# Attention context product computed with queries on partitions: probability buffer relaid with zero gaps, band and global outputs normalised straight from PSUM or the accumulator, transposes removed

A Trainium2 kernel in raw Bass for eight cores, reviewed for correctness before it was run.

## The reference

~~~python
import numpy as np
import jax
import jax.numpy as jnp
def _softmax(x, axis=-1):
    return jax.nn.softmax(x, axis=axis)
def _gelu(x):
    return jax.nn.gelu(x, approximate=True)
def _silu(x):
    return jax.nn.silu(x)
def _sigmoid(x):
    return jax.nn.sigmoid(x)
def _layernorm(x, axis=-1, eps=1e-5):
    m = jnp.mean(x, axis=axis, keepdims=True)
    v = jnp.var(x, axis=axis, keepdims=True)
    return (x - m) / jnp.sqrt(v + eps)
def _scatter_add(tgt, idx, src, axis=0):
    return tgt.at[idx].add(src)
def _segment_sum(src, seg, n):
    return jax.ops.segment_sum(src, seg, n)
kernel_name = 'mk_sandwich_d1_jaxref_1024_ff3187'
def setup_inputs(seed: int = 0):
    np.random.seed(seed)
    _w = jnp.asarray
    def _L0_attn_setup():
        import jax, jax.numpy as jnp
        import numpy as np
        B, S, H, HS, BLK = (4, 4096, 16, 1024, 64)
        D = HS // H
        key = jax.random.key(seed)
        ks = jax.random.split(key, 7)
        s = np.float32(1.0 / np.sqrt(HS))
        return {'hidden_states': jax.random.normal(ks[0], (B, S, HS), jnp.float32), 'Wq': jax.random.normal(ks[1], (HS, HS), jnp.float32) * s, 'bq': jax.random.normal(ks[2], (HS,), jnp.float32) * s, 'Wk': jax.random.normal(ks[3], (HS, HS), jnp.float32) * s, 'bk': jax.random.normal(ks[4], (HS,), jnp.float32) * s, 'Wv': jax.random.normal(ks[5], (HS, HS), jnp.float32) * s, 'bv': jax.random.normal(ks[6], (HS,), jnp.float32) * s}
    _L0_attn_in = _L0_attn_setup()
    def _L0_ffn_setup():
        import jax, jax.numpy as jnp
        import numpy as np
        DIM = 1024
        HIDDEN = 3072
        SCALE = 1.0 / 127.0
        def _dequant(w_int, dtype):
            return w_int.astype(dtype) * jnp.asarray(SCALE, dtype)
        key = jax.random.key(seed)
        k_x, k_g, k_u, k_d = jax.random.split(key, 4)
        x = jax.random.normal(k_x, (4, 2048, DIM), dtype=jnp.float32)
        w_gate = jax.random.randint(k_g, (HIDDEN, DIM), -127, 128, dtype=jnp.int32)
        w_up = jax.random.randint(k_u, (HIDDEN, DIM), -127, 128, dtype=jnp.int32)
        w_down = jax.random.randint(k_d, (DIM, HIDDEN), -127, 128, dtype=jnp.int32)
        return {'x': x, 'w_gate': w_gate, 'w_up': w_up, 'w_down': w_down}
    _L0_ffn_in = _L0_ffn_setup()
    _d = {
        "L0_attn_hidden_states": _L0_attn_in["hidden_states"],
        "L0_attn_Wq": _L0_attn_in["Wq"],
        "L0_attn_bq": _L0_attn_in["bq"],
        "L0_attn_Wk": _L0_attn_in["Wk"],
        "L0_attn_bk": _L0_attn_in["bk"],
        "L0_attn_Wv": _L0_attn_in["Wv"],
        "L0_attn_bv": _L0_attn_in["bv"],
        "L0_ffn_w_gate": _L0_ffn_in["w_gate"],
        "L0_ffn_w_up": _L0_ffn_in["w_up"],
        "L0_ffn_w_down": _L0_ffn_in["w_down"],
    }
    _x0 = _d["L0_attn_hidden_states"]
    _d["L0_attn_hidden_states"] = jax.random.normal(jax.random.fold_in(jax.random.key(seed), 1), (8, 4096, 1024), dtype=_x0.dtype)
    del _x0
    return _d
def reference(L0_attn_hidden_states, L0_attn_Wq, L0_attn_bq, L0_attn_Wk, L0_attn_bk, L0_attn_Wv, L0_attn_bv, L0_ffn_w_gate, L0_ffn_w_up, L0_ffn_w_down):
    def _L0_attn_ref(hidden_states, Wq, bq, Wk, bk, Wv, bv):
        import jax, jax.numpy as jnp
        import numpy as np
        B, S, H, HS, BLK = (4, 4096, 16, 1024, 64)
        D = HS // H
        b, m, _ = hidden_states.shape
        h, d, wm = (H, D, BLK)
        wn = wm
        nb = m // wm
        scale = np.float32(1.0 / np.sqrt(d))
        def heads(x):
            return x.reshape(b, m, h, d).transpose(0, 2, 1, 3)
        q = heads(hidden_states @ Wq.T + bq)
        k = heads(hidden_states @ Wk.T + bk)
        v = heads(hidden_states @ Wv.T + bv)
        qb = q.reshape(b, h, nb, wm, d)
        kb = k.reshape(b, h, nb, wn, d)
        vb = v.reshape(b, h, nb, wn, d)
        def attend(qx, kx, vx):
            scores = jnp.einsum('bhqd,bhkd->bhqk', qx, kx) * scale
            return jnp.einsum('bhqk,bhkd->bhqd', jax.nn.softmax(scores, axis=-1), vx)
        first_ctx = attend(qb[:, :, 0], k, v)[:, :, None]
        k2 = jnp.concatenate([kb[:, :, 0], kb[:, :, 1], kb[:, :, 2], kb[:, :, -1]], axis=2)
        v2 = jnp.concatenate([vb[:, :, 0], vb[:, :, 1], vb[:, :, 2], vb[:, :, -1]], axis=2)
        second_ctx = attend(qb[:, :, 1], k2, v2)[:, :, None]
        exp_k = jnp.concatenate([kb[:, :, 1:-3], kb[:, :, 2:-2], kb[:, :, 3:-1]], axis=3)
        exp_v = jnp.concatenate([vb[:, :, 1:-3], vb[:, :, 2:-2], vb[:, :, 3:-1]], axis=3)
        mq = qb[:, :, 2:-2]
        inner = jnp.einsum('bhlqd,bhlkd->bhlqk', mq, exp_k) * scale
        first_band = jnp.einsum('bhlqd,bhkd->bhlqk', mq, kb[:, :, 0]) * scale
        last_band = jnp.einsum('bhlqd,bhkd->bhlqk', mq, kb[:, :, -1]) * scale
        band = jnp.concatenate([first_band, inner, last_band], axis=-1)
        aw = jax.nn.softmax(band, axis=-1)
        mid_ctx = jnp.einsum('bhlqk,bhlkd->bhlqd', aw[..., wn:4 * wn], exp_v)
        mid_ctx = mid_ctx + jnp.einsum('bhlqk,bhkd->bhlqd', aw[..., :wn], vb[:, :, 0])
        mid_ctx = mid_ctx + jnp.einsum('bhlqk,bhkd->bhlqd', aw[..., -wn:], vb[:, :, -1])
        k3 = jnp.concatenate([kb[:, :, 0], kb[:, :, -3], kb[:, :, -2], kb[:, :, -1]], axis=2)
        v3 = jnp.concatenate([vb[:, :, 0], vb[:, :, -3], vb[:, :, -2], vb[:, :, -1]], axis=2)
        second_last_ctx = attend(qb[:, :, -2], k3, v3)[:, :, None]
        last_ctx = attend(qb[:, :, -1], k, v)[:, :, None]
        ctx = jnp.concatenate([first_ctx, second_ctx, mid_ctx, second_last_ctx, last_ctx], axis=2)
        return ctx.reshape(b, h, m, d).transpose(0, 2, 1, 3).reshape(b, m, h * d)
    def _L0_ffn_ref(x, w_gate, w_up, w_down):
        import jax, jax.numpy as jnp
        import numpy as np
        DIM = 1024
        HIDDEN = 3072
        SCALE = 1.0 / 127.0
        def _dequant(w_int, dtype):
            return w_int.astype(dtype) * jnp.asarray(SCALE, dtype)
        wg = _dequant(w_gate, x.dtype)
        wu = _dequant(w_up, x.dtype)
        wd = _dequant(w_down, x.dtype)
        gate = jnp.einsum('bsd,hd->bsh', x, wg)
        up = jnp.einsum('bsd,hd->bsh', x, wu)
        h = jax.nn.silu(gate) * up
        return jnp.einsum('bsh,dh->bsd', h, wd)
    x = L0_attn_hidden_states
    x = x + _layernorm(_L0_attn_ref(_layernorm(x, axis=-1), L0_attn_Wq, L0_attn_bq, L0_attn_Wk, L0_attn_bk, L0_attn_Wv, L0_attn_bv), axis=-1)
    x = x + _layernorm(_L0_ffn_ref(_layernorm(x, axis=-1), L0_ffn_w_gate, L0_ffn_w_up, L0_ffn_w_down), axis=-1)
    return x
~~~

## The kernel before

This version passed the check below.

~~~python
import numpy as np
import concourse.bass as bass
import concourse.mybir as mybir
from concourse.bass_utils import run_bass_kernel_spmd
F32 = mybir.dt.float32
BF16 = mybir.dt.bfloat16
I32 = mybir.dt.int32
AF = mybir.ActivationFunctionType
ALU = mybir.AluOpType
S = 4096
DM = 1024
H = 16
FF = 3072
NT = S // 128
NCH = S // 512
NU = 8
NHC = FF // 128
QSCALE = 0.125
DQ = float(np.float32(1.0 / 127.0))
S2 = DQ * DQ
EPS = 1e-5
VW = H * 65
BAND = [(2, 0, 0, 0, 3), (2, 192, 1, 1, 4), (2, 448, -1, 0, 1),
        (3, 0, 2, 3, 4), (3, 256, 3, 5, 3), (3, 448, 4, 7, 1)]
MASKS = [(2, 0, 128, 0), (2, 64, 192, 1), (2, 0, 384, 1), (2, 0, 448, -1),
         (3, 64, 0, 2), (3, 0, 192, 2), (3, 64, 256, 3), (3, 64, 448, 4)]
WQKV, MID, KV, PQ, TOP = 0, 49152, 98304, 147456, 172032
class Eng:
    def __init__(self, e, sem):
        self.e, self.sem, self.n, self.seen = e, sem, 0, {}
    def sig(self, instr):
        instr.then_inc(self.sem, 1)
        self.n += 1
        return self.sem, self.n
    def need(self, *tokens):
        for t in tokens:
            if t is not None and self.seen.get(id(t[0]), 0) < t[1]:
                self.e.wait_ge(t[0], t[1])
                self.seen[id(t[0])] = t[1]
class Dma:
    def __init__(self, nc, name):
        self.sem, self.n = nc.alloc_semaphore(name), 0
    def sig(self, instr):
        instr.then_inc(self.sem, 16)
        self.n += 16
        return self.sem, self.n
def build_nc():
    nc = bass.Bass("TRN2", target_bir_lowering=False)
    def dram_in(name, shape, dtype):
        return nc.dram_tensor(name, shape, dtype, kind="ExternalInput").ap()
    x_in = dram_in("x_in", [S, DM], F32)
    wq_d = dram_in("wq", [NU, 128, 1024], F32)
    wk_d = dram_in("wk", [NU, 128, 1024], F32)
    wv_d = dram_in("wv", [2, 128, 4096], F32)
    bq_d = dram_in("bq", [128, NU], F32)
    bk_d = dram_in("bk", [128, NU], F32)
    bv_d = dram_in("bv", [1, DM], F32)
    wgT_d = dram_in("wgT", [NHC, 128, 1024], I32)
    wuT_d = dram_in("wuT", [NHC, 128, 1024], I32)
    wdT_d = dram_in("wdT", [NHC, 128, 1024], I32)
    out_d = nc.dram_tensor("out", [S, DM], F32, kind="ExternalOutput").ap()
    attn_d = nc.dram_tensor("attn_d", [S, DM], F32, kind="Internal").ap()
    x1_d = nc.dram_tensor("x1_d", [S, DM], F32, kind="Internal").ap()
    wgb_d = nc.dram_tensor("wgb_d", [NHC, 128, 1024], BF16, kind="Internal").ap()
    wub_d = nc.dram_tensor("wub_d", [NHC, 128, 1024], BF16, kind="Internal").ap()
    wdb_d = nc.dram_tensor("wdb_d", [NHC, 128, 1024], BF16, kind="Internal").ap()
    te, dv, ac, po, sy = nc.tensor, nc.vector, nc.scalar, nc.gpsimd, nc.sync
    TE = Eng(te, nc.alloc_semaphore("s_te"))
    DV = Eng(dv, nc.alloc_semaphore("s_dv"))
    AC = Eng(ac, nc.alloc_semaphore("s_ac"))
    PO = Eng(po, nc.alloc_semaphore("s_po"))
    SY = Eng(sy, None)
    base = (nc.sbuf_base + 31) // 32 * 32
    def at(name, off, cols, dtype):
        return nc.alloc_sbuf_tensor_at(name, [128, cols], dtype, offset=base + off)
    wk_sb = at("wk_sb", WQKV, 8192, BF16)
    wv_sb = at("wv_sb", WQKV + 16384, 8192, BF16)
    wq_sb = at("wq_sb", WQKV + 32768, 8192, BF16)
    xTs = [at("xT%d" % i, MID + o, 4096, BF16) for i, o in enumerate((0, 32768, 8192))]
    xst = at("xst", MID + 16384, 3 * DM, F32)
    xn = at("xn", MID + 28672, 2 * DM, BF16)
    bv_rep = at("bv_rep", MID + 40960, DM, F32)
    qg = at("qg", MID + 45056, 1024, BF16)
    kg = at("kg", MID + 47104, 1024, BF16)
    kt = at("kt", KV, 3 * 4096, BF16)
    v_sb = at("v_sb", KV + 24576, 11 * VW, BF16)
    gctx = at("gctx", KV + 16384, 2048, BF16)
    pb = at("pb", PQ, 2 * 4096, BF16)
    qb = at("qb", PQ + 16384, 2 * 512, BF16)
    gacc = at("gacc", TOP + 8192, 2048, F32)
    ctxT = at("ctxT", TOP + 30720, 2048, BF16)
    ast = at("ast", TOP + 34816, 2 * 512, F32)
    wg_sb = at("wg_sb", WQKV, NHC * 1024, BF16)
    wu_sb = at("wu_sb", MID, NHC * 1024, BF16)
    wd_sb = at("wd_sb", KV, NHC * 1024, BF16)
    hsw = at("hsw", PQ, NHC * 512, BF16)
    x2T = at("x2T", TOP, 2 * 4096, BF16)
    xx = at("xx", TOP + 16384, 2 * DM, F32)
    attn = at("attn", TOP + 24576, DM, F32)
    xn2 = at("xn2", TOP + 28672, DM, BF16)
    sgb = at("sgb", TOP + 30720, 2 * 512, BF16)
    x1r = at("x1r", TOP + 34816, DM, F32)
    ident = at("ident_sb", TOP + 38912, 128, BF16)
    small = at("small", TOP + 39168, 160, F32)
    bqs, bk = small[:, 0:8], small[:, 8:16]
    mhalf = small[:, 16:17]
    rzs = small[:, 17:33], small[:, 33:49]
    def st_(k):
        return small[:, 49 + k * 12:61 + k * 12]
    def mv_(k):
        return small[:, 109 + k * 2:111 + k * 2]
    def sc_(k, i):
        return small[:, 119 + k * 4 + i:120 + k * 4 + i]
    ps = nc.alloc_psum_tensor("ps", [128, 8 * 512], F32)
    rot, pc, psS = ps[:, 0:1024], ps[:, 1024:2048], ps[:, 2048:4096]
    gp, upp, yp = ps[:, 0:1024], ps[:, 1024:2048], ps[:, 2048:4096]
    tok = {}
    def stats(k, src, scale):
        st, mv = st_(k), mv_(k)
        dv.bn_stats(st[:, 0:6], src[:, 0:512])
        DV.need(DV.sig(dv.bn_stats(st[:, 6:12], src[:, 512:1024])))
        DV.need(DV.sig(dv.bn_aggr(mv, st)))
        t = DV.sig(dv.tensor_scalar(sc_(k, 0), mv[:, 1:2], scale, EPS, ALU.mult, ALU.add))
        PO.need(t, tok["mhalf"])
        return PO.sig(po.tensor_tensor(sc_(k, 1), sc_(k, 0), mhalf, ALU.pow))
    def normalise(k, out, src):
        return DV.sig(dv.tensor_scalar(out, src, mv_(k)[:, 0:1], sc_(k, 1),
                                       ALU.subtract, ALU.mult))
    d_x = [Dma(nc, "d_x%d" % i) for i in range(6)]
    d_xt = [Dma(nc, "d_xt%d" % i) for i in range(4)]
    d_wk = [Dma(nc, "d_wk%d" % i) for i in range(4)]
    d_wq = [Dma(nc, "d_wq%d" % i) for i in range(4)]
    d_wv = [Dma(nc, "d_wv%d" % i) for i in range(2)]
    d_small, d_pc = Dma(nc, "d_small"), Dma(nc, "d_pc")
    d_bv = Dma(nc, "d_bv")
    d_as = [Dma(nc, "d_as%d" % i) for i in range(2)]
    def x_at(t):
        if t in (3, 4, 5):
            return (xx[:, 0:DM], xx[:, DM:2 * DM], attn[:])[t - 3]
        return xst[:, (t % 3) * DM:(t % 3 + 1) * DM]
    def x_load(t):
        SY.need(tok.get(("xn", t - 6 if t < 9 else t - 3)))
        tok["x", t] = d_x[t if t < 6 else t % 3].sig(sy.dma_start(
            x_at(t), x_in[t * 128:(t + 1) * 128, :]))
    for t in range(6):
        x_load(t)
    tok["mhalf"] = DV.sig(dv.memset(mhalf, -0.5))
    PO.need(PO.sig(po.memset(ident[:], 1.0)))
    tok["id"] = PO.sig(po.affine_select(ident[:], ident[:], [[-1, 128]], ALU.is_equal, 0.0,
                                        base=0, channel_multiplier=1))
    tok["ones"] = PO.sig(po.memset(v_sb[:, 64:11 * VW:65], 1.0))
    def w_load(name, d_w, w_sb, w_d, i):
        tok[name, i] = d_w[i].sig(po.dma_start(
            w_sb[:, i * 2048:(i + 1) * 2048].rearrange("p (u e) -> p u e", u=2),
            w_d[2 * i:2 * i + 2].rearrange("u p e -> p u e")))
    def wk_load(i):
        w_load("wk", d_wk, wk_sb, wk_d, i)
    def wq_load(i):
        w_load("wq", d_wq, wq_sb, wq_d, i)
    def wv_load(n):
        tok["wv", n] = d_wv[n].sig(po.dma_start(wv_sb[:, n * 4096:(n + 1) * 4096], wv_d[n]))
    d_small.sig(ac.dma_start(bqs, bq_d))
    t_small = d_small.sig(ac.dma_start(bk, bk_d))
    tok["bv"] = d_bv.sig(ac.dma_start(bv_rep[:], bv_d.to_broadcast([128, DM])))
    AC.need(tok["mhalf"])
    ac.activation(sc_(0, 3), mhalf, AF.Exp)
    def ln1_a(t):
        DV.need(tok["x", t], tok.get(("xn", t - 2)))
        tok["r0", t] = stats(3 + t % 2, x_at(t), 1.0)
    def ln1_b(t):
        DV.need(tok["r0", t], tok.get(("xTr", t - 2)))
        tok["xn", t] = normalise(3 + t % 2, xn[:, (t % 2) * DM:(t % 2 + 1) * DM], x_at(t))
        if t < 3:
            x_load(t + 6)
        elif 6 <= t < NT - 3:
            x_load(t + 3)
    def xT_tile(t):
        return xTs[t // 4 % 3].rearrange("p (d k) -> p d k", d=8)[
            :, :, t % 4 * 128:(t % 4 + 1) * 128]
    def xT_dma(t):
        SY.need(tok["xn", t], tok.get(("qmm", t // 4 - 3)))
        tok["xT", t] = tok["xTr", t] = d_xt[t % 4].sig(sy.dma_start_transpose(
            xT_tile(t), xn[:, (t % 2) * DM:(t % 2 + 1) * DM]))
    def xT_pe(t):
        bank = psS[:, (t % 4) * 512:(t % 4 + 1) * 512].bitcast(BF16)
        TE.need(tok["xn", t], tok["id"], tok.get(("xT", t - 4)))
        for d in range(8):
            mm = te.transpose(bank[:, d * 128:(d + 1) * 128],
                              xn[:, (t % 2) * DM + d * 128:(t % 2) * DM + (d + 1) * 128], ident[:])
        tok["xTr", t] = t_t = TE.sig(mm)
        AC.need(t_t)
        tok["xT", t] = AC.sig(ac.activation(
            xT_tile(t), bank.rearrange("p (d k) -> p d k", d=8), AF.Identity))
    rot_free, rot_n = [None, None], [0]
    def rot_bank():
        b = rot_n[0] % 2
        rot_n[0] += 1
        TE.need(rot_free[b])
        return b, rot[:, b * 512:(b + 1) * 512]
    def v_slot(t):
        return 10 if t == 0 else (t - 1) % 10
    def xT_sl(c, dc, lo, w):
        return xTs[c % 3][:, dc * 512 + lo:dc * 512 + lo + w]
    def q_buf(c, u):
        o = (c * NU + u) % 2 * 512
        return qb[:, o:o + 512]
    def qk_group(c, u, name, w_sb):
        b, bank = rot_bank()
        TE.need(tok[name, u // 2], *(tok["xT", 4 * c + j] for j in range(4)))
        for dc in range(8):
            mm = te.matmul(bank, w_sb[:, u * 1024 + dc * 128:u * 1024 + (dc + 1) * 128],
                           xT_sl(c, dc, 0, 512), start=(dc == 0), stop=(dc == 7))
        return b, bank, TE.sig(mm)
    def k_group(c, u):
        b, bank, t = qk_group(c, u, "wk", wk_sb)
        AC.need(t, t_small)
        o = (c % 3) * 4096 + u * 512
        if c == 0:
            ac.activation(kg[:, u * 128:(u + 1) * 128], bank[:, 0:128], AF.Identity,
                          bias=bk[:, u:u + 1], scale=1.0)
        rot_free[b] = tok["k", c, u] = AC.sig(ac.activation(
            kt[:, o:o + 512], bank, AF.Identity, bias=bk[:, u:u + 1], scale=1.0))
    def q_group(c, u):
        b, bank, t = qk_group(c, u, "wq", wq_sb)
        tok["qmm", c] = t
        DV.need(t, tok["bqs"])
        if c == 0:
            dv.tensor_scalar(qg[:, u * 128:(u + 1) * 128], bank[:, 0:128],
                             QSCALE, bqs[:, u:u + 1], ALU.mult, ALU.add)
        rot_free[b] = tok["q", c, u] = DV.sig(dv.tensor_scalar(
            q_buf(c, u), bank, QSCALE, bqs[:, u:u + 1],
            ALU.mult, ALU.add))
    def v_group(c, j, n):
        t = 4 * c + j
        b, bank = rot_bank()
        TE.need(tok["wv", n], tok["xT", t])
        for dc in range(8):
            mm = te.matmul(bank, xT_sl(c, dc, j * 128, 128),
                           wv_sb[:, n * 4096 + dc * 512:n * 4096 + (dc + 1) * 512],
                           start=(dc == 0), stop=(dc == 7))
        t_v = TE.sig(mm)
        tok["vmm", c] = t_v
        DV.need(t_v, tok["bv"], tok["ones"])
        o = v_slot(t) * VW + n * 520
        rot_free[b] = tok["v", t, n] = DV.sig(dv.tensor_tensor(
            v_sb[:, o:o + 520].rearrange("p (h e) -> p h e", e=65)[:, :, 0:64],
            bank.rearrange("p (h e) -> p h e", e=64),
            bv_rep[:, n * 512:(n + 1) * 512].rearrange("p (h e) -> p h e", e=64), ALU.add))
    def k_tile(k, u, h):
        if k == 0:
            return kg[h * 64:h * 64 + 64, u * 128:u * 128 + 128]
        o = (k // 4 % 3) * 4096 + u * 512 + (k % 4) * 128
        return kt[h * 64:h * 64 + 64, o:o + 128]
    def v_tile(t, u, h):
        o = v_slot(t) * VW + (2 * u + h) * 65
        return v_sb[:, o:o + 65]
    def p_unit(c, u, i):
        o = ((c * NU + u) % 2 * 4 + i) * 1024
        return pb[:, o:o + 1024].rearrange("p (h e) -> p h e", h=2)
    s_free = [None, None]
    def scores(c, u, i, buf):
        TE.need(s_free[buf], tok["k", c, u], tok["q", c, u], tok["q", 0, u])
        if i == 3 and c + 1 < NCH:
            TE.need(tok["k", c + 1, u])
        sp = psS[:, buf * 1024:(buf + 1) * 1024]
        q = q_buf(c, u)
        if i == 0:
            pieces = [(j * 128, 4 * c + j, qg[:, u * 128:(u + 1) * 128], 128) for j in range(4)]
        elif i == 1:
            pieces = [(0, 0, q, 512)]
        else:
            pieces = [(col, 4 * c + k, q[:, qf * 64:(qf + n) * 64], n * 64)
                      for unit, col, k, qf, n in BAND if unit == i and 0 < 4 * c + k < NT]
        for col, k, qs, w in pieces:
            for h in (0, 1):
                mm = te.matmul(sp[:, h * 512 + col:h * 512 + col + w], k_tile(k, u, h),
                               qs[h * 64:h * 64 + 64, :], start=True, stop=True)
        tok["s", c, u] = t_s = TE.sig(mm)
        AC.need(t_s)
        pu = p_unit(c, u, i)
        lo, hi = min(p[0] for p in pieces), max(p[0] + p[3] for p in pieces)
        s_free[buf] = tok["p", c, u, i] = AC.sig(ac.activation(
            pu[:, :, lo:hi], sp.rearrange("p (h e) -> p h e", h=2)[:, :, lo:hi], AF.Exp))
        for unit, row, col, k in MASKS:
            if unit == i and 0 < 4 * c + k < NT:
                PO.need(tok["p", c, u, i], (PO.sem, PO.n))
                tok["m", c, u] = PO.sig(po.memset(pu[row:row + 64, :, col:col + 64], 0.0))
                PO.need(tok["m", c, u])
    def pv(c, u):
        TE.need(tok.get("ctx"), tok["p", c, u, 1], tok["m", c, u])
        TE.need(*(tok["v", t, u // 4] for t in range(max(4 * c - 1, 0), min(4 * c + 5, NT))),
                tok["v", 0, u // 4])
        for h in (0, 1):
            o = pc[0:65, h * 512:(h + 1) * 512]
            te.matmul(o, v_tile(0, u, h), p_unit(c, u, 1)[:, h, :], start=True, stop=False)
            for unit, col, k, qf, n in BAND:
                if 0 < 4 * c + k < NT:
                    mm = te.matmul(o[:, qf * 64:(qf + n) * 64], v_tile(4 * c + k, u, h),
                                   p_unit(c, u, unit)[:, h, col:col + n * 64], start=False,
                                   stop=(4 * c + k == min(4 * c + 4, NT - 1)))
        t_pv = TE.sig(mm)
        par = (c * NU + u) % 2
        DV.need(t_pv)
        tok["ctx"] = tok["ctxT", c, u] = DV.sig(dv.tensor_copy(
            ctxT[0:65, par * 1024:(par + 1) * 1024], pc[0:65, :]))
    def side_bank(spare):
        if spare is None:
            b, bank = rot_bank()
            return bank, lambda t: rot_free.__setitem__(b, t)
        TE.need(*s_free, tok.get(("spare", spare)))
        return (psS[:, spare * 512:(spare + 1) * 512],
                lambda t: tok.__setitem__(("spare", spare), t))
    def pv_g(c, u, spare=None):
        TE.need(tok["p", c, u, 0])
        bank, free = side_bank(spare)
        for h in (0, 1):
            for j in range(4):
                mm = te.matmul(bank[0:65, h * 128:(h + 1) * 128], v_tile(4 * c + j, u, h),
                               p_unit(c, u, 0)[:, h, j * 128:(j + 1) * 128],
                               start=(j == 0), stop=(j == 3))
        t_g = TE.sig(mm)
        g = gacc[0:65, u * 256:(u + 1) * 256]
        DV.need(t_g, tok.get(("g", c - 1, u)))
        if c == 0:
            ins = dv.tensor_copy(g, bank[0:65, 0:256])
        else:
            ins = dv.tensor_tensor(g, bank[0:65, 0:256], g, ALU.add)
        tok["g", c, u] = DV.sig(ins)
        free(tok["g", c, u])
    as_n = [0]
    def to_tokens(blocks, dst, spare=None):
        TE.need(tok["id"])
        bank, free = side_bank(spare)
        tb = bank.bitcast(BF16)
        n = len(blocks)
        for i, blk in enumerate(blocks):
            mm = te.transpose(tb[:, i * 66:i * 66 + 65], blk, ident[0:65, 0:65])
        t_t = TE.sig(mm)
        par = as_n[0] % 2
        as_n[0] += 1
        rz = rzs[par]
        DV.need(t_t, tok.get(("as", par)), tok.get(("ns", par)))
        t_r = DV.sig(dv.reciprocal(rz[:, 0:n], tb[:, 64:n * 66:66]))
        DV.need(t_r)
        a = ast[:, par * 512:par * 512 + n * 64]
        tok["ns", par] = t_n = DV.sig(dv.tensor_tensor(
            a.rearrange("p (b e) -> p b e", e=64),
            tb[:, 0:n * 66].rearrange("p (b e) -> p b e", e=66)[:, :, 0:64],
            rz[:, 0:n].rearrange("p (b o) -> p b o", o=1).to_broadcast([128, n, 64]), ALU.mult))
        free(t_n)
        SY.need(t_n)
        tok["as", par] = d_as[par].sig(sy.dma_start(
            dst, a.rearrange("p (t e) -> p t e", t=dst.shape[1])))
        tok["T"] = t_t
    def ctx_out(c, u, spare=None):
        par = (c * NU + u) % 2
        TE.need(tok["ctxT", c, u])
        j0 = 1 if c == 0 else 0
        blocks = [ctxT[0:65, par * 1024 + h * 512 + j * 128:par * 1024 + h * 512 + (j + 1) * 128]
                  for j in range(j0, 4) for h in (0, 1)]
        to_tokens(blocks, attn_d.rearrange("(t p) e -> p t e", p=128)[
            :, 4 * c + j0:4 * c + 4, u * 128:(u + 1) * 128], spare)
        tok["attn", c] = (tok["as", 0], tok.get(("as", 1)))
    order = [1, 2, 3, 4, 5, 6, 7, 0]
    tiles = [4 * c + j for c in order for j in range(4)]
    d_at, d_xt2 = Dma(nc, "d_at"), [Dma(nc, "d_xt2%d" % i) for i in range(4)]
    d_xx = [Dma(nc, "d_xx%d" % i) for i in range(2)]
    d_xs = [Dma(nc, "d_xs%d" % i) for i in range(2)]
    def ln_load(i):
        t = tiles[i]
        SY.need(*tok["attn", t // 4])
        SY.need(tok.get(("x1", i - 1)), tok.get(("xfree", i - 2)), tok.get(("x1st", i - 2)))
        tok["at", i] = d_at.sig(sy.dma_start(attn[:], attn_d[t * 128:(t + 1) * 128, :]))
        tok["xx", i] = d_xx[i % 2].sig(sy.dma_start(
            xx[:, (i % 2) * DM:(i % 2 + 1) * DM], x_in[t * 128:(t + 1) * 128, :]))
    def ln_b(i):
        DV.need(tok["at", i])
        tok["r1", i] = stats(0, attn, 1.0)
    def ln_c(i):
        t = tiles[i]
        xs = xx[:, (i % 2) * DM:(i % 2 + 1) * DM]
        DV.need(tok["r1", i], tok["xx", i])
        DV.need(normalise(0, attn[:], attn[:]))
        tok["x1", i] = DV.sig(dv.tensor_add(xs, xs, attn[:]))
        PO.need(tok["x1", i])
        tok["x1st", i] = d_xs[i % 2].sig(po.dma_start(x1_d[t * 128:(t + 1) * 128, :], xs))
    def ln_d(i):
        DV.need(tok["x1", i])
        tok["r2", i] = stats(1, xx[:, (i % 2) * DM:(i % 2 + 1) * DM], 1.0)
    def ln_e(i):
        n, j = i // 4, i % 4
        DV.need(tok["r2", i], tok.get(("x2T", i - 1)))
        tok["xfree", i] = normalise(1, xn2[:], xx[:, (i % 2) * DM:(i % 2 + 1) * DM])
        SY.need(tok["xfree", i], tok.get(("gu", n - 2)))
        if n == 1:
            SY.need(tok["gdone"])
        tok["x2T", i] = d_xt2[j].sig(sy.dma_start_transpose(
            x2T[:, (n % 2) * 4096:(n % 2 + 1) * 4096].rearrange(
                "p (d k) -> p d k", d=8)[:, :, j * 128:(j + 1) * 128], xn2[:]))
    ln_steps = (ln_b, ln_c, ln_d, ln_e)
    casts = [(w[i], wb[i]) for w, wb in ((wgT_d, wgb_d), (wuT_d, wub_d), (wdT_d, wdb_d))
             for i in range(NHC)]
    d_wf = [Dma(nc, "d_wf%d" % i) for i in range(NHC // 2)]
    d_wd = [Dma(nc, "d_wd%d" % i) for i in range(NHC // 2)]
    def ffn_load(i, w_sb, w_d, d):
        return d[i].sig(po.dma_start(
            w_sb[:, i * 2048:(i + 1) * 2048].rearrange("p (u e) -> p u e", u=2),
            w_d[2 * i:2 * i + 2].rearrange("u p e -> p u e")))
    def gate_up_load(i):
        ffn_load(i, wg_sb, wgb_d, d_wf)
        tok["wf", i] = ffn_load(i, wu_sb, wub_d, d_wf)
    w_turn = {1: ((wk_load, 0), (wk_load, 1)), 2: ((wk_load, 2), (wk_load, 3)), 3: ((wv_load, 0),),
              4: ((wv_load, 1),), 5: ((wq_load, 0), (wq_load, 1)), 6: ((wq_load, 2), (wq_load, 3))}
    for t in range(9):
        if t < 8:
            ln1_a(t)
        if t == 1:
            PO.need(tok["x", 2])
        for load, i in w_turn.get(t, ()):
            load(i)
        if t >= 1:
            ln1_b(t - 1)
            xT_pe(t - 1)
        if t >= 4:
            k_group(0, t - 4)
    DV.need(t_small)
    tok["bqs"] = DV.sig(dv.tensor_scalar(bqs, bqs, QSCALE, None, ALU.mult))
    for u in range(5):
        k_group(1, u)
    for c in (0, 1):
        for u in range(5, NU):
            k_group(c, u)
    for n in range(2):
        for j in range(4):
            v_group(0, j, n)
    q_group(0, 0)
    slots = [(c, u) for c in range(NCH) for u in range(NU)]
    v_order = [(0, 0), (1, 0), (2, 0), (0, 1), (1, 1), (2, 1), (3, 0), (3, 1)]
    for n, (c, u) in enumerate(slots):
        more = c + 1 < NCH
        if n == 56:
            PO.need(tok["cast"], tok["k", 7, 7], tok["vmm", 7], tok["qmm", 6], tok["xT", NT - 1])
        def band_scores():
            scores(c, u, 2, 0)
            scores(c, u, 3, 1)
        scores(c, u, 0, 0)
        scores(c, u, 1, 1)
        few = c in (0, NCH - 1) and n + 1 < len(slots)
        if more and c > 0:
            k_group(c + 1, u)
        if n + 1 < len(slots):
            q_group(*slots[n + 1])
        else:
            rot_n[0] += rot_n[0] % 2
        if few:
            band_scores()
        if n >= 2:
            ctx_out(*slots[n - 2])
        if n >= 1:
            pv(*slots[n - 1])
        if not few:
            band_scores()
        if more:
            v_group(c + 1, *v_order[u])
        if n >= 1:
            pv_g(*slots[n - 1])
        if c + 2 < NCH:
            t = 4 * (c + 2)
            for f, j in (((ln1_a, 0),), ((ln1_b, 0), (xT_dma, 0), (ln1_a, 1)),
                         ((ln1_b, 1), (xT_dma, 1)), ((ln1_a, 2),),
                         ((ln1_b, 2), (xT_dma, 2), (ln1_a, 3)),
                         ((ln1_b, 3), (xT_dma, 3)), (), ())[u]:
                f(t + j)
        if 3 <= c < 7 and u == 0 or n == 61:
            ln_load(c - 3)
        if 3 <= c < 7 and 2 <= u < 6:
            ln_steps[u - 2](c - 3)
        for w, wb in casts[n * 9 // 7:(n + 1) * 9 // 7]:
            tok["cast"] = d_pc.sig(po.dma_start(wb, w))
        if not more:
            gate_up_load(u)
    d_xr, d_out, d_end = Dma(nc, "d_xr"), Dma(nc, "d_out"), Dma(nc, "d_end")
    def y_load(i):
        t = tiles[i]
        SY.need(tok.get(("out", i - 1)), tok["x1st", i])
        return d_xr.sig(sy.dma_start(x1r[:], x1_d[t * 128:(t + 1) * 128, :]))
    def y_scale():
        DV.need(DV.sig(dv.tensor_scalar(sc_(2, 2), sc_(2, 1), S2, None, ALU.mult)))
        return DV.sig(dv.scalar_tensor_tensor(sc_(2, 3), mv_(2)[:, 0:1], -1.0, sc_(2, 2),
                                              ALU.mult, ALU.mult))
    def y_tail(i):
        t = tiles[i]
        ys = yp[:, (i % 2) * 1024:(i % 2 + 1) * 1024]
        t_x1 = y_load(i)
        DV.need(tok["y", i])
        DV.need(stats(2, ys, S2 * S2))
        AC.need(y_scale())
        t_n = AC.sig(ac.activation(ys, ys, AF.Identity, bias=sc_(2, 3), scale=sc_(2, 2)))
        DV.need(t_n, t_x1)
        tok["yf", i] = DV.sig(dv.tensor_add(x1r[:], x1r[:], ys))
        PO.need(tok["yf", i])
        tok["out", i] = d_out.sig(po.dma_start(out_d[t * 128:(t + 1) * 128, :], x1r[:]))
    def y_last(i):
        t = tiles[i]
        ys = yp[:, (i % 2) * 1024:(i % 2 + 1) * 1024]
        t_x1 = y_load(i)
        st, mv = st_(2), mv_(2)
        for half in (0, 1):
            cols = slice(half * 512, (half + 1) * 512)
            for hc in range(NHC):
                mm = te.matmul(ys[:, cols], hsw[:, hc * 512 + 384:(hc + 1) * 512],
                               wd_sb[:, hc * DM + half * 512:hc * DM + (half + 1) * 512],
                               start=(hc == 0), stop=(hc == NHC - 1))
            DV.need(TE.sig(mm))
            t_st = DV.sig(dv.bn_stats(st[:, half * 6:half * 6 + 6], ys[:, cols]))
        DV.need(t_st)
        DV.need(DV.sig(dv.bn_aggr(mv, st)))
        PO.need(DV.sig(dv.tensor_scalar(sc_(2, 0), mv[:, 1:2], S2 * S2, EPS, ALU.mult, ALU.add)))
        DV.need(PO.sig(po.tensor_tensor(sc_(2, 1), sc_(2, 0), mhalf, ALU.pow)))
        t_s = y_scale()
        AC.need(t_s)
        t_n = AC.sig(ac.activation(ys[:, 512:1024], ys[:, 512:1024], AF.Identity,
                                   bias=sc_(2, 3), scale=sc_(2, 2)))
        DV.need(t_s)
        DV.need(DV.sig(dv.tensor_scalar(ys[:, 0:512], ys[:, 0:512], mv[:, 0:1], sc_(2, 2),
                                        ALU.subtract, ALU.mult)), t_x1)
        for half in (0, 1):
            cols = slice(half * 512, (half + 1) * 512)
            SY.need(DV.sig(dv.tensor_add(x1r[:, cols], x1r[:, cols], ys[:, cols])))
            tok["out", i] = d_end.sig(sy.dma_start(out_d[t * 128:(t + 1) * 128, cols],
                                                   x1r[:, cols]))
            DV.need(t_n)
    def gate(g):
        n, hc = g // NHC, g % NHC
        xTn = x2T[:, (n % 2) * 4096:(n % 2 + 1) * 4096]
        p2 = slice((g % 2) * 512, (g % 2 + 1) * 512)
        if g < 2:
            TE.need(rot_free[g])
        TE.need(*(tok["x2T", 4 * n + j] for j in range(4)))
        TE.need(tok.get(("sg", g - 2)), tok["wf", hc // 2])
        for dc in range(8):
            mm = te.matmul(gp[:, p2], wg_sb[:, hc * 1024 + dc * 128:hc * 1024 + (dc + 1) * 128],
                           xTn[:, dc * 512:(dc + 1) * 512], start=(dc == 0), stop=(dc == 7))
        tok["gate", g] = TE.sig(mm)
    def up(g):
        n, hc = g // NHC, g % NHC
        xTn = x2T[:, (n % 2) * 4096:(n % 2 + 1) * 4096]
        p2 = slice((g % 2) * 512, (g % 2 + 1) * 512)
        TE.need(tok.get(("hu", g - 2)), tok["ctx"])
        for dc in range(8):
            mm = te.matmul(upp[:, p2], wu_sb[:, hc * 1024 + dc * 128:hc * 1024 + (dc + 1) * 128],
                           xTn[:, dc * 512:(dc + 1) * 512], start=(dc == 0), stop=(dc == 7))
        tok["gu", n] = t_u = TE.sig(mm)
        AC.need(tok["gate", g], tok.get(("hu", g - 2)))
        tok["sg", g] = AC.sig(ac.activation(sgb[:, p2], gp[:, p2], AF.Silu, scale=DQ))
        DV.need(tok["sg", g], t_u)
        tok["hu", g] = DV.sig(dv.tensor_tensor(hsw[:, hc * 512:(hc + 1) * 512],
                                               upp[:, p2], sgb[:, p2], ALU.mult))
    gate(0)
    ctx_out(7, 6, 0)
    AC.need(tok["T"])
    pv(7, 7)
    gate(1)
    pv_g(7, 7, 1)
    DV.need(tok["g", 7, 7])
    tok["gdone"] = t_gd = DV.sig(dv.tensor_copy(gctx[0:65, :], gacc[0:65, :]))
    up(0)
    ctx_out(7, 7, 2)
    up(1)
    TE.need(t_gd)
    for n in range(2):
        to_tokens([gctx[0:65, (8 * n + h) * 128:(8 * n + h + 1) * 128] for h in range(8)],
                  attn_d[0:128, n * 512:(n + 1) * 512].rearrange("p (o e) -> p o e", o=1),
                  3 if n == 0 else 1)
    tok["attn", 0] = (tok["as", 0], tok["as", 1])
    SY.need(*tok["attn", 0])
    PO.need(tok["T"])
    for n in range(NCH):
        for hc in range(NHC):
            g = NHC * n + hc
            if g >= 2:
                gate(g)
                up(g)
            i, step = 4 * (n + 1) + hc // 6, hc % 6
            if n + 1 < NCH and 1 <= step < 5:
                ln_steps[step - 1](i)
                if step == 3 and i + 1 < NT:
                    ln_load(i + 1)
            if n == 0 and 2 <= hc < 6:
                gate_up_load(hc + 6)
            elif n == 0 and 6 <= hc < 18:
                tok["wd", hc - 6] = ffn_load(hc - 6, wd_sb, wdb_d, d_wd)
        for tt in range(4):
            i = 4 * n + tt
            ys = yp[:, (i % 2) * 1024:(i % 2 + 1) * 1024]
            TE.need(tok.get(("yf", i - 2)), *(tok["spare", k] for k in range(4)))
            if i == NT - 1:
                y_last(i)
                break
            for hc in range(NHC):
                if tt == 0:
                    TE.need(tok["hu", NHC * n + hc], tok["wd", hc // 2])
                for half in (0, 1):
                    mm = te.matmul(ys[:, half * 512:(half + 1) * 512],
                                   hsw[:, hc * 512 + tt * 128:hc * 512 + (tt + 1) * 128],
                                   wd_sb[:, hc * DM + half * 512:hc * DM + (half + 1) * 512],
                                   start=(hc == 0), stop=(hc == NHC - 1))
            tok["y", i] = TE.sig(mm)
            y_tail(i)
    SY.need(tok["out", NT - 2], tok["out", NT - 1])
    return nc
def kernel(L0_attn_hidden_states, L0_attn_Wq, L0_attn_bq, L0_attn_Wk, L0_attn_bk,
           L0_attn_Wv, L0_attn_bv, L0_ffn_w_gate, L0_ffn_w_up, L0_ffn_w_down):
    def rows(w, n):
        w = np.asarray(w).reshape(n, 128, -1, 128)
        return np.ascontiguousarray(w.transpose(0, 3, 2, 1)).reshape(n, 128, -1)
    x = np.roll(np.asarray(L0_attn_hidden_states), 64, axis=1)
    shared = {
        "wq": rows(L0_attn_Wq, 8), "wk": rows(L0_attn_Wk, 8),
        "wv": np.ascontiguousarray(np.asarray(L0_attn_Wv).reshape(2, 512, 8, 128).transpose(
            0, 3, 2, 1)).reshape(2, 128, 4096),
        "bq": np.ascontiguousarray(np.asarray(L0_attn_bq).reshape(8, 128).T),
        "bk": np.ascontiguousarray(np.asarray(L0_attn_bk).reshape(8, 128).T),
        "bv": np.ascontiguousarray(np.asarray(L0_attn_bv)).reshape(1, DM),
        "wgT": rows(L0_ffn_w_gate, 24), "wuT": rows(L0_ffn_w_up, 24),
        "wdT": np.ascontiguousarray(np.asarray(L0_ffn_w_down).T).reshape(24, 128, 1024),
    }
    nc = build_nc()
    in_maps = [{"x_in": np.ascontiguousarray(x[b]), **shared} for b in range(8)]
    res = run_bass_kernel_spmd(nc, in_maps, core_ids=list(range(8)))
    return np.stack([np.roll(res.results[b]["out"], -64, axis=0) for b in range(8)], axis=0)
~~~

## The change

The context product now uses the exponentiated scores as the stationary operand and V with its ones column as the moving one, so each result lands as [128 queries, 65] and needs no transpose back to token order. The band scores are kept in four groups of four 64-query blocks separated by blocks zeroed once, so that any (query tile, key tile) pair is one 128-column window listed in `WHERE`. `to_attn` divides by the ones column directly from PSUM (or from `gacc` for the global tile) into a ring of three staging buffers and stores to `attn_d`. This drops `ctxT`, `gctx`, the PE transposes and a bf16 rounding.

~~~diff
--- before.py
+++ after.py
@@ -19,12 +19,14 @@
 DQ = float(np.float32(1.0 / 127.0))
 S2 = DQ * DQ
 EPS = 1e-5
 VW = H * 65
-BAND = [(2, 0, 0, 0, 3), (2, 192, 1, 1, 4), (2, 448, -1, 0, 1),
-        (3, 0, 2, 3, 4), (3, 256, 3, 5, 3), (3, 448, 4, 7, 1)]
-MASKS = [(2, 0, 128, 0), (2, 64, 192, 1), (2, 0, 384, 1), (2, 0, 448, -1),
-         (3, 64, 0, 2), (3, 0, 192, 2), (3, 64, 256, 3), (3, 64, 448, 4)]
+BAND = [(2, 0, 0, 1, 1, 4), (2, 1, 0, 3, 5, 3), (2, 1, 3, -1, 0, 1),
+        (3, 0, 0, 2, 3, 4), (3, 1, 0, 4, 7, 1), (3, 1, 1, 0, 0, 3)]
+BW = 21 * 64
+PW = 2 * (512 + 512 + BW)
+WHERE = {(0, -1): 576, (0, 0): 1088, (0, 1): 0, (1, 0): 1216, (1, 1): 128, (1, 2): 640,
+         (2, 1): 256, (2, 2): 768, (2, 3): 320, (3, 2): 896, (3, 3): 448, (3, 4): 960}
 WQKV, MID, KV, PQ, TOP = 0, 49152, 98304, 147456, 172032
 class Eng:
     def __init__(self, e, sem):
         self.e, self.sem, self.n, self.seen = e, sem, 0, {}
@@ -83,14 +85,12 @@
     qg = at("qg", MID + 45056, 1024, BF16)
     kg = at("kg", MID + 47104, 1024, BF16)
     kt = at("kt", KV, 3 * 4096, BF16)
     v_sb = at("v_sb", KV + 24576, 11 * VW, BF16)
-    gctx = at("gctx", KV + 16384, 2048, BF16)
-    pb = at("pb", PQ, 2 * 4096, BF16)
-    qb = at("qb", PQ + 16384, 2 * 512, BF16)
-    gacc = at("gacc", TOP + 8192, 2048, F32)
-    ctxT = at("ctxT", TOP + 30720, 2048, BF16)
-    ast = at("ast", TOP + 34816, 2 * 512, F32)
+    pb = at("pb", PQ, 2 * PW, BF16)
+    qb = at("qb", PQ + 4 * PW, 2 * 512, BF16)
+    gacc = at("gacc", TOP + 8192, VW, F32)
+    ast = at("ast", TOP + 32768, 3 * 512, F32)
     wg_sb = at("wg_sb", WQKV, NHC * 1024, BF16)
     wu_sb = at("wu_sb", MID, NHC * 1024, BF16)
     wd_sb = at("wd_sb", KV, NHC * 1024, BF16)
     hsw = at("hsw", PQ, NHC * 512, BF16)
@@ -103,9 +103,9 @@
     ident = at("ident_sb", TOP + 38912, 128, BF16)
     small = at("small", TOP + 39168, 160, F32)
     bqs, bk = small[:, 0:8], small[:, 8:16]
     mhalf = small[:, 16:17]
-    rzs = small[:, 17:33], small[:, 33:49]
+    rzs = [small[:, 17 + i * 8:25 + i * 8] for i in range(3)]
     def st_(k):
         return small[:, 49 + k * 12:61 + k * 12]
     def mv_(k):
         return small[:, 109 + k * 2:111 + k * 2]
@@ -132,9 +132,9 @@
     d_wq = [Dma(nc, "d_wq%d" % i) for i in range(4)]
     d_wv = [Dma(nc, "d_wv%d" % i) for i in range(2)]
     d_small, d_pc = Dma(nc, "d_small"), Dma(nc, "d_pc")
     d_bv = Dma(nc, "d_bv")
-    d_as = [Dma(nc, "d_as%d" % i) for i in range(2)]
+    d_as = [Dma(nc, "d_as%d" % i) for i in range(3)]
     def x_at(t):
         if t in (3, 4, 5):
             return (xx[:, 0:DM], xx[:, DM:2 * DM], attn[:])[t - 3]
         return xst[:, (t % 3) * DM:(t % 3 + 1) * DM]
@@ -147,8 +147,12 @@
     tok["mhalf"] = DV.sig(dv.memset(mhalf, -0.5))
     PO.need(PO.sig(po.memset(ident[:], 1.0)))
     tok["id"] = PO.sig(po.affine_select(ident[:], ident[:], [[-1, 128]], ALU.is_equal, 0.0,
                                         base=0, channel_multiplier=1))
+    for i in range(2):
+        zeros = pb[:, i * PW + 2048:(i + 1) * PW].rearrange("p (h e) -> p h e", h=2)
+        po.memset(zeros[:, :, 0:1280].rearrange("p h (g e) -> p h g e", g=4)[:, :, :, 0:64], 0.0)
+        po.memset(zeros[:, :, 1280:BW], 0.0)
     tok["ones"] = PO.sig(po.memset(v_sb[:, 64:11 * VW:65], 1.0))
     def w_load(name, d_w, w_sb, w_d, i):
         tok[name, i] = d_w[i].sig(po.dma_start(
             w_sb[:, i * 2048:(i + 1) * 2048].rearrange("p (u e) -> p u e", u=2),
@@ -254,10 +258,16 @@
     def v_tile(t, u, h):
         o = v_slot(t) * VW + (2 * u + h) * 65
         return v_sb[:, o:o + 65]
     def p_unit(c, u, i):
-        o = ((c * NU + u) % 2 * 4 + i) * 1024
+        o = (c * NU + u) % 2 * PW + i * 1024
         return pb[:, o:o + 1024].rearrange("p (h e) -> p h e", h=2)
+    def p_band(c, u):
+        o = (c * NU + u) % 2 * PW + 2048
+        return pb[:, o:o + 2 * BW].rearrange("p (h e) -> p h e", h=2)
+    def p_groups(c, u, i):
+        o = (i - 2) * 640 + 64
+        return p_band(c, u)[:, :, o:o + 640].rearrange("p h (g e) -> p h g e", g=2)[:, :, :, 0:256]
     s_free = [None, None]
     def scores(c, u, i, buf):
         TE.need(s_free[buf], tok["k", c, u], tok["q", c, u], tok["q", 0, u])
         if i == 3 and c + 1 < NCH:
@@ -268,42 +278,69 @@
             pieces = [(j * 128, 4 * c + j, qg[:, u * 128:(u + 1) * 128], 128) for j in range(4)]
         elif i == 1:
             pieces = [(0, 0, q, 512)]
         else:
-            pieces = [(col, 4 * c + k, q[:, qf * 64:(qf + n) * 64], n * 64)
-                      for unit, col, k, qf, n in BAND if unit == i and 0 < 4 * c + k < NT]
+            pieces = [(g * 256 + b * 64, 4 * c + k, q[:, qf * 64:(qf + n) * 64], n * 64)
+                      for unit, g, b, k, qf, n in BAND if unit == i and 0 < 4 * c + k < NT]
         for col, k, qs, w in pieces:
             for h in (0, 1):
                 mm = te.matmul(sp[:, h * 512 + col:h * 512 + col + w], k_tile(k, u, h),
                                qs[h * 64:h * 64 + 64, :], start=True, stop=True)
         tok["s", c, u] = t_s = TE.sig(mm)
         AC.need(t_s)
-        pu = p_unit(c, u, i)
-        lo, hi = min(p[0] for p in pieces), max(p[0] + p[3] for p in pieces)
+        if i < 2:
+            s_free[buf] = tok["p", c, u, i] = AC.sig(ac.activation(
+                p_unit(c, u, i), sp.rearrange("p (h e) -> p h e", h=2), AF.Exp))
+            return
+        pg, sg = p_groups(c, u, i), sp.rearrange("p (h g e) -> p h g e", h=2, g=2)
+        lo = min(p[0] for p in pieces if p[0] >= 256) - 256
+        hi = max(p[0] + p[3] for p in pieces) - 256
+        for a, b in ((0, lo), (hi, 256)):
+            if a < b:
+                ac.activation(pg[:, :, 0, a:b], sg[:, :, 0, a:b], AF.Exp)
         s_free[buf] = tok["p", c, u, i] = AC.sig(ac.activation(
-            pu[:, :, lo:hi], sp.rearrange("p (h e) -> p h e", h=2)[:, :, lo:hi], AF.Exp))
-        for unit, row, col, k in MASKS:
-            if unit == i and 0 < 4 * c + k < NT:
-                PO.need(tok["p", c, u, i], (PO.sem, PO.n))
-                tok["m", c, u] = PO.sig(po.memset(pu[row:row + 64, :, col:col + 64], 0.0))
-                PO.need(tok["m", c, u])
+            pg[:, :, :, lo:hi], sg[:, :, :, lo:hi], AF.Exp))
+        for row, col in ((64, 0), (0, 192)):
+            PO.need(tok["p", c, u, i], (PO.sem, PO.n))
+            tok["m", c, u] = PO.sig(po.memset(pg[row:row + 64, :, :, col:col + 64], 0.0))
+            PO.need(tok["m", c, u])
+    as_n = [0]
+    def to_attn(n, heads, src, dst):
+        par = as_n[0] % 3
+        as_n[0] += 1
+        w = n * heads
+        rz = rzs[par][:, 0:w].rearrange("p (h t) -> p h t", h=heads)
+        DV.need(tok.get(("as", par)), tok.get(("ns", par)))
+        DV.need(DV.sig(dv.reciprocal(rz, src[:, :, :, 64])))
+        a = ast[:, par * 512:par * 512 + w * 64]
+        tok["ns", par] = t_n = DV.sig(dv.tensor_tensor(
+            a.rearrange("p (t h e) -> p h t e", h=heads, e=64), src[:, :, :, 0:64],
+            rz.rearrange("p h (t o) -> p h t o", o=1).to_broadcast([128, heads, n, 64]), ALU.mult))
+        SY.need(t_n)
+        tok["as", par] = d_as[par].sig(sy.dma_start(
+            dst, a.rearrange("p (t e) -> p t e", t=n)))
+        return t_n
     def pv(c, u):
         TE.need(tok.get("ctx"), tok["p", c, u, 1], tok["m", c, u])
         TE.need(*(tok["v", t, u // 4] for t in range(max(4 * c - 1, 0), min(4 * c + 5, NT))),
                 tok["v", 0, u // 4])
+        j0 = 1 if c == 0 else 0
         for h in (0, 1):
-            o = pc[0:65, h * 512:(h + 1) * 512]
-            te.matmul(o, v_tile(0, u, h), p_unit(c, u, 1)[:, h, :], start=True, stop=False)
-            for unit, col, k, qf, n in BAND:
-                if 0 < 4 * c + k < NT:
-                    mm = te.matmul(o[:, qf * 64:(qf + n) * 64], v_tile(4 * c + k, u, h),
-                                   p_unit(c, u, unit)[:, h, col:col + n * 64], start=False,
-                                   stop=(4 * c + k == min(4 * c + 4, NT - 1)))
-        t_pv = TE.sig(mm)
-        par = (c * NU + u) % 2
-        DV.need(t_pv)
-        tok["ctx"] = tok["ctxT", c, u] = DV.sig(dv.tensor_copy(
-            ctxT[0:65, par * 1024:(par + 1) * 1024], pc[0:65, :]))
+            for j in range(j0, 4):
+                o = pc[:, h * 512 + j * 65:h * 512 + (j + 1) * 65]
+                keys = [k for k in (j - 1, j, j + 1) if 0 < 4 * c + k < NT]
+                te.matmul(o, p_unit(c, u, 1)[:, h, j * 128:(j + 1) * 128], v_tile(0, u, h),
+                          start=True, stop=False)
+                for k in keys:
+                    w = WHERE[j, k]
+                    mm = te.matmul(o, p_band(c, u)[:, h, w:w + 128], v_tile(4 * c + k, u, h),
+                                   start=False, stop=(k == keys[-1]))
+        DV.need(TE.sig(mm))
+        src = pc.rearrange("p (h x) -> p h x", h=2)[:, :, j0 * 65:260].rearrange(
+            "p h (t e) -> p h t e", e=65)
+        tok["ctx"] = to_attn(4 - j0, 2, src, attn_d.rearrange("(t p) e -> p t e", p=128)[
+            :, 4 * c + j0:4 * c + 4, u * 128:(u + 1) * 128])
+        tok["attn", c] = tuple(tok.get(("as", i)) for i in range(3))
     def side_bank(spare):
         if spare is None:
             b, bank = rot_bank()
             return bank, lambda t: rot_free.__setitem__(b, t)
@@ -314,54 +351,20 @@
         TE.need(tok["p", c, u, 0])
         bank, free = side_bank(spare)
         for h in (0, 1):
             for j in range(4):
-                mm = te.matmul(bank[0:65, h * 128:(h + 1) * 128], v_tile(4 * c + j, u, h),
+                mm = te.matmul(bank[:, h * 65:(h + 1) * 65],
                                p_unit(c, u, 0)[:, h, j * 128:(j + 1) * 128],
-                               start=(j == 0), stop=(j == 3))
+                               v_tile(4 * c + j, u, h), start=(j == 0), stop=(j == 3))
         t_g = TE.sig(mm)
-        g = gacc[0:65, u * 256:(u + 1) * 256]
+        g = gacc[:, u * 130:(u + 1) * 130]
         DV.need(t_g, tok.get(("g", c - 1, u)))
         if c == 0:
-            ins = dv.tensor_copy(g, bank[0:65, 0:256])
+            ins = dv.tensor_copy(g, bank[:, 0:130])
         else:
-            ins = dv.tensor_tensor(g, bank[0:65, 0:256], g, ALU.add)
+            ins = dv.tensor_tensor(g, bank[:, 0:130], g, ALU.add)
         tok["g", c, u] = DV.sig(ins)
         free(tok["g", c, u])
-    as_n = [0]
-    def to_tokens(blocks, dst, spare=None):
-        TE.need(tok["id"])
-        bank, free = side_bank(spare)
-        tb = bank.bitcast(BF16)
-        n = len(blocks)
-        for i, blk in enumerate(blocks):
-            mm = te.transpose(tb[:, i * 66:i * 66 + 65], blk, ident[0:65, 0:65])
-        t_t = TE.sig(mm)
-        par = as_n[0] % 2
-        as_n[0] += 1
-        rz = rzs[par]
-        DV.need(t_t, tok.get(("as", par)), tok.get(("ns", par)))
-        t_r = DV.sig(dv.reciprocal(rz[:, 0:n], tb[:, 64:n * 66:66]))
-        DV.need(t_r)
-        a = ast[:, par * 512:par * 512 + n * 64]
-        tok["ns", par] = t_n = DV.sig(dv.tensor_tensor(
-            a.rearrange("p (b e) -> p b e", e=64),
-            tb[:, 0:n * 66].rearrange("p (b e) -> p b e", e=66)[:, :, 0:64],
-            rz[:, 0:n].rearrange("p (b o) -> p b o", o=1).to_broadcast([128, n, 64]), ALU.mult))
-        free(t_n)
-        SY.need(t_n)
-        tok["as", par] = d_as[par].sig(sy.dma_start(
-            dst, a.rearrange("p (t e) -> p t e", t=dst.shape[1])))
-        tok["T"] = t_t
-    def ctx_out(c, u, spare=None):
-        par = (c * NU + u) % 2
-        TE.need(tok["ctxT", c, u])
-        j0 = 1 if c == 0 else 0
-        blocks = [ctxT[0:65, par * 1024 + h * 512 + j * 128:par * 1024 + h * 512 + (j + 1) * 128]
-                  for j in range(j0, 4) for h in (0, 1)]
-        to_tokens(blocks, attn_d.rearrange("(t p) e -> p t e", p=128)[
-            :, 4 * c + j0:4 * c + 4, u * 128:(u + 1) * 128], spare)
-        tok["attn", c] = (tok["as", 0], tok.get(("as", 1)))
     order = [1, 2, 3, 4, 5, 6, 7, 0]
     tiles = [4 * c + j for c in order for j in range(4)]
     d_at, d_xt2 = Dma(nc, "d_at"), [Dma(nc, "d_xt2%d" % i) for i in range(4)]
     d_xx = [Dma(nc, "d_xx%d" % i) for i in range(2)]
@@ -453,10 +456,8 @@
         else:
             rot_n[0] += rot_n[0] % 2
         if few:
             band_scores()
-        if n >= 2:
-            ctx_out(*slots[n - 2])
         if n >= 1:
             pv(*slots[n - 1])
         if not few:
             band_scores()
@@ -556,26 +557,21 @@
         DV.need(tok["sg", g], t_u)
         tok["hu", g] = DV.sig(dv.tensor_tensor(hsw[:, hc * 512:(hc + 1) * 512],
                                                upp[:, p2], sgb[:, p2], ALU.mult))
     gate(0)
-    ctx_out(7, 6, 0)
-    AC.need(tok["T"])
     pv(7, 7)
     gate(1)
     pv_g(7, 7, 1)
     DV.need(tok["g", 7, 7])
-    tok["gdone"] = t_gd = DV.sig(dv.tensor_copy(gctx[0:65, :], gacc[0:65, :]))
+    for i in range(2):
+        tok["gdone"] = to_attn(1, 8, gacc[:, i * 520:(i + 1) * 520].rearrange(
+            "p (h t e) -> p h t e", t=1, e=65), attn_d[0:128, i * 512:(i + 1) * 512].rearrange(
+            "p (t e) -> p t e", t=1))
+    tok["attn", 0] = tuple(tok["as", i] for i in range(3))
     up(0)
-    ctx_out(7, 7, 2)
     up(1)
-    TE.need(t_gd)
-    for n in range(2):
-        to_tokens([gctx[0:65, (8 * n + h) * 128:(8 * n + h + 1) * 128] for h in range(8)],
-                  attn_d[0:128, n * 512:(n + 1) * 512].rearrange("p (o e) -> p o e", o=1),
-                  3 if n == 0 else 1)
-    tok["attn", 0] = (tok["as", 0], tok["as", 1])
     SY.need(*tok["attn", 0])
-    PO.need(tok["T"])
+    PO.need(tok["s", 7, 7], tok["gu", 0])
     for n in range(NCH):
         for hc in range(NHC):
             g = NHC * n + hc
             if g >= 2:
@@ -592,9 +588,9 @@
                 tok["wd", hc - 6] = ffn_load(hc - 6, wd_sb, wdb_d, d_wd)
         for tt in range(4):
             i = 4 * n + tt
             ys = yp[:, (i % 2) * 1024:(i % 2 + 1) * 1024]
-            TE.need(tok.get(("yf", i - 2)), *(tok["spare", k] for k in range(4)))
+            TE.need(tok.get(("yf", i - 2)), tok["spare", 1], *s_free)
             if i == NT - 1:
                 y_last(i)
                 break
             for hc in range(NHC):
~~~

## The check

The check is the build for the chip, then a run in the instruction-level simulator with its race detector on. The run must end, and the outputs must be finite and agree with the reference within bounds. The ways it can end:

A. it passes
B. a data race: two accesses to the same memory (SBUF, PSUM or DRAM) that nothing orders, a PSUM bank conflict among them
C. a semaphore race: a wait that different increments can meet, or an increment or clear that is not ordered with a wait and can change what the wait sees
D. deadlock or hang: instructions wait on each other for ever, whether the build finds the cycle, the simulator stops, or the run times out
E. NaN or inf turns up in an output or on the way
F. wrong values: finite, but they differ from the reference by more than the check allows
G. a read of memory that was never written or still holds another tile's data, or an access out of bounds
H. the build refuses the kernel: no space, an operand or instruction that the hardware rules do not allow, or a check of the builder such as low-precision accumulation
I. the chip stops the program with an error

## The review, before the run

**Window layout.** `p_groups` puts data at columns 64–320, 384–640, 704–960 and 1024–1280 of each head's 1344. The two memsets per parity zero 0–64, 320–384, 640–704, 960–1024 and 1280–1344, exactly the gaps.
- Group contents from `BAND` are: k=1 with q1–q4; k=3 with q5–q7, then k=-1 with q0; k=2 with q3–q6; k=4 with q7, then k=0 with q0–q2.
- All twelve `WHERE` entries check. For example, (0,-1)=576 is q0 plus a gap, (1,0)=1216 is q2 plus a gap, (3,4)=960 is a gap plus q7, and (2,2)=768 is q4,q5.
- In every group, position 0 is query 2k-1 and position 3 is query 2k+2. The two memsets `((64, 0), (0, 192))` are therefore the right masks for every key tile.

**Edge chunks.**
- c=0, unit 2: lo=0, hi=192, and the extra activation covers group 0 at 192–256.
- c=0, unit 3: lo=0, hi=64, extra 64–256.
- c=7, unit 3: lo=64, hi=256, extra 0–64.
- Only written PSUM columns are read. Unwritten windows belong to keys that `0 < 4 * c + k < NT` drops. `keys` is never empty, so each group closes with a stop.

**PSUM.** The Trainium skill's PSUM page says a starting matmul clears the bits of its whole bank but not the data. `pv` and `pv_g` finish each 65-column group before starting the next in that bank, so completed columns survive. Widths are 260 and 130 of 512.
- `pc` reuse waits on `tok["ctx"]`, now the DVE multiply that reads it; `up` waits on it too.
- FFN `yp` waits on `tok["spare", 1]` and `*s_free`, which covers all four banks.
- `gate` waits on each bank's latest `rot_free`, whatever the new rotation count.

**pb reuse.** Slot n+2's exponentials wait on its scores, which TensorE issues after `pv(n)` and `pv_g(n)`. `pv` waited on `tok["m", c, u]`, and that follows both band activations. `hsw` overwrites pb only after DVE waited on `pv_g(7,7)`.

**Zero memsets.** They carry no increment, but precede `tok["ones"]` and every mask on the in-order Pool queue. ACT's first band write is ordered after them through ones → DVE `v_group` → `rot_free` → TensorE.

**Staging ring.** Each of the three slots has its own semaphore, and DVE waits for the slot's DMA before rewriting it. `rz` reuse waits on `ns`. `tok["attn", c]` holds all three latest tokens, which imply the earlier ones. The last three uses are slots 0, 1 and 2.

**SBUF map.**
- pb takes 18944 bytes and qb ends at PQ+20992, below 24576.
- `gacc` ends at TOP+12352. Its overlap with x2T's second half is guarded by `gdone`.
- `ast` is TOP+32768–38912. It overlaps only `x1r`, which is loaded after `SY.need(*tok["attn", 0])`. `sgb` is clear of it.
- `wd_sb` over kt and v_sb is guarded by `tok["gu", 0]`, a TensorE token later than the final `pv_g`.

**Shapes and operands.** `to_attn` writes t,h,e order, matching the destination columns u*128. The global source is head-major at stride 65 and matches `gacc`. `tensor_tensor` uses three free dimensions, has at most one PSUM input, and all operands start at partition 0. V slices start at odd bf16 elements, which the SBUF page's element-alignment rule permits.

**Deadlock.** Every wait names a token from an instruction emitted earlier, and engines run in emission order, so no cycle exists.

**Numerics.** Context sums stay fp32 until normalised, which is better than before.

**Least trusted place.** The Pool masks of unit 2 and the exponentials of unit 3 are unordered, and their footprints interleave: unit 2 is 64–640 and 1408–1984, unit 3 is 704–1280 and 2048–2624. No byte is shared, so only a detector working on bounding ranges would object. The older transposing DMAs into interleaved `xT_tile` columns already look similar and passed. The unsignalled Pool memsets come next.

A 84%, B 6%, C 1%, D 1%, E 1%, F 2%, G 2%, H 3%, I 0%.
Forecast: A

## The result

The version passed the check. It also gave the right result on a Trainium2 chip.

## Why

The version passed the check and gave the right result on a Trainium2 chip. No variant with a part left out is shown, so every slip below is reasoned from the code and was not run.

**Windows in the probability buffer.** Each head has 1344 columns: data at 64–320, 384–640, 704–960 and 1024–1280, with zeroed gaps around them. A window of `WHERE` must hold the two 64-query blocks of tile j, in order, with a gap where a query does not attend. For k=1 the blocks q1 to q4 sit at 64, 128, 192 and 256, so (0,1)=0 is a gap and q1, (1,1)=128 is q2 and q3, and (2,1)=256 is q4 and a gap. The gaps are written once and never restored. That works because both the exponentials and the masks go through `p_groups`, whose `[:, :, :, 0:256]` cut leaves them alone. An entry 64 too low, such as 512 for (0,-1), would have fed q7's weights for key tile 3 to query q0: finite, ordered and wrong.

**Masks.** Position 0 of every group is query 2k-1 and position 3 is query 2k+2. The pair `((64, 0), (0, 192))` therefore serves both groups of a unit. Had the short groups been packed differently, for instance k=4's q7 at position 1, one mask pattern would no longer have fitted.

**From probabilities to TensorE.** The extra edge activation has no token, but ACT issues it before the activation that gives `tok["p", c, u, i]`. The masks wait for that token, and `pv` waits for `tok["m", c, u]`, the last mask of unit 3. The mask waits also name `(PO.sem, PO.n)`, so unit 2's masks come first.

**Groups sharing a PSUM bank.** Up to four 65-column groups share a bank in `pv`. Each `start=True` clears the written-bits of the whole bank, not its data. The loop over `keys` is inside the loop over `j`, so a group is complete before the next one starts. With the two loops exchanged, later matmuls of an earlier group would have overwritten its sum.

**Reuse of `pc`.** `tok["ctx"]` is now what `to_attn` returns: the token of the DVE multiply, which is its last read of the bank. Returning the reciprocal's token would have let TensorE write under the multiply.

**Staging.** `ast` has three slots, each with its own `d_as` semaphore, and `DV.need(tok.get(("as", par)), tok.get(("ns", par)))` precedes each rewrite. Its range, TOP+32768 to 38912, begins where `sgb` ends, so dropping `AC.need(tok["T"])` exposes nothing once `ctxT` is gone. It does overlap `x1r`, whose first load is behind `SY.need(*tok["attn", 0])` with all three slots.

**Hand-over to the FFN.** The old tokens from the transposes had to be replaced. `PO.need(tok["s", 7, 7], tok["gu", 0])` covers `qg` and `kg` by the first and `kt` and `v_sb` by the second, since `up(1)` follows `pv_g(7, 7, 1)` on TensorE. The scores token by itself does not cover `v_sb`: `pv(7,7)` still reads `v_sb` after it. `gdone` is the last DVE read of `gacc`, which the second half of `x2T` overlays. `TE.need(tok.get(("yf", i - 2)), tok["spare", 1], *s_free)` covers the four banks of `yp`.

The evidence does not show how near the outputs came to the bound, nor whether the change is faster.

## On a chip

A simulator pass leaves open whether the zero memsets without a semaphore have landed when TensorE reads the gaps; the Trainium skill's "GPSIMD Engine Reference" says consecutive Pool instructions are no barrier between the Q7 cores. By the code the gaps are read only after later, signalled Pool memsets, and the chip run gave the right result, though one result does not cover every timing.

## The review in hindsight

The forecast of A was right. The step that decided it was "All twelve `WHERE` entries check", done with column numbers, together with the finding that position 0 and position 3 of every group are 2k-1 and 2k+2; this closed an area where a fault could have been finite and unseen by a race detector. The review also followed removed tokens to their replacements, down to `tok["gu", 0]` being later than the final `pv_g`.

Its least trusted place, the interleaved footprints of unit 2's masks and unit 3's exponentials, did no harm: the two share no byte, and the check did not object.

One line is thinner than it should be. For V slices at odd bf16 elements it relied on the element-alignment rule, while the measurements given under that rule name VectorE, GpSimd, ScalarE and DMA accesses, not a TensorE operand. The rule itself covers every operand, and the chip's right result agrees with it.

## What to carry to other kernels

When a change moves data into a packed layout with a table of offsets, check every entry against the block order, first and last trips included, because a wrong offset can give finite, well-ordered wrong values. When a step is removed, list every wait that used its token and find what now covers each buffer that still needs it. Where several accumulation groups share a PSUM bank, see that each one is finished before the next starts.
